# Conditioned block: attention, selective scan, feed-forward and LoRA experts

A Trainium2 kernel in raw Bass, and a series of changes to it. Each change is traced through the code, then its result is given.

The kernel runs 32 batches through layer norms with conditioning rows, four-group attention, a selective scan, a feed-forward part and routed LoRA experts. Each engine has its own program in one block and takes its steps from `ORDER`, turn by turn; `Signal` and `Batch` turn a per-batch count into an absolute semaphore wait. The scan has 64 entries per batch: Pool fills `state` slots, ScalarE writes decays into the three `pD` banks, VectorE scans, Pool or VectorE multiplies by C, and TensorE adds the results into `pY`. SP moves the B and C rows from `dbc` to `bc_d` in DRAM and broadcasts them unit by unit into the four slots of `bc`. Semaphore waits alone order the engines and the DMAs against one another.

## The inputs

The reference program's inputs, by name, type and shape:

~~~text
L0_attn_x: float32 [32, 512, 256]
L0_attn_ln1_w: float32 [256]
L0_attn_ln1_b: float32 [256]
L0_attn_ln2_w: float32 [256]
L0_attn_ln2_b: float32 [256]
L0_attn_q_w: float32 [256, 256]
L0_attn_q_b: float32 [256]
L0_attn_k_w: float32 [256, 256]
L0_attn_k_b: float32 [256]
L0_attn_v_w: float32 [256, 256]
L0_attn_v_b: float32 [256]
L0_attn_o_w: float32 [256, 256]
L0_attn_o_b: float32 [256]
L0_attn_in_proj_w: float32 [256, 1024]
L0_attn_conv_w: float32 [512, 4]
L0_attn_conv_b: float32 [512]
L0_attn_x_proj_w: float32 [512, 48]
L0_attn_dt_w: float32 [16, 512]
L0_attn_dt_b: float32 [512]
L0_attn_A_log: float32 [512, 16]
L0_attn_D_param: float32 [512]
L0_attn_ssm_out_w: float32 [512, 256]
L0_attn_mix_weight: float32 [256]
L0_attn_ffn_w1: float32 [256, 1024]
L0_attn_ffn_b1: float32 [1024]
L0_attn_ffn_w2: float32 [1024, 256]
L0_attn_ffn_b2: float32 [256]
L0_ffn_base_w: float32 [256, 256]
L0_ffn_base_b: float32 [256]
L0_ffn_lora_A: float32 [8, 256, 16]
L0_ffn_lora_B: float32 [8, 16, 256]
L0_ffn_router_w: float32 [8, 256]
L0_ffn_router_b: float32 [8]
L0_c: float32 [32, 256]
L0_wmod: float32 [256, 1536]
~~~

## The kernel

This version passes the check below. Parts that the changes do not touch are left out, as marked.

~~~python
from contextlib import ExitStack
import concourse.bass as bass
from concourse import mybir
ALU = mybir.AluOpType
ACT = mybir.ActivationFunctionType
F32 = mybir.dt.float32
BF16 = mybir.dt.bfloat16
AX_X = mybir.AxisListType.X
B, L, D = 32, 512, 256
P = 128
TB = L // P
KT = D // P
H, HD = 16, 16
G = 4
NG = H // G
DI = 2 * D
J = DI // P
N = 16
R = 16
K_CONV = 4
FF = 4 * D
FT = FF // P
E, LR = 8, 16
EPS = 1e-5
LORA_SCALE = 2.0
SOFTPLUS_CAP = 80.0
JP = 2
UNITS = N * J // JP
SCANS = UNITS * JP
PASSES = J // JP
PASS = SCANS // PASSES
BANKS = 3
DECAYS = 3
DECAY_BANK = [e % DECAYS for e in range(SCANS)]
if DECAYS == 3:
    DECAY_BANK[-1] = 1
RING = 8
BC_SLOTS = 4
POOL_C = [e for e in range(SCANS) if e % 8 == 7]
DVE_C = [e for e in range(SCANS) if e not in POOL_C]
Q_PART = [0, 0, 1, 1, 2, 0]
K_PART = [0, 1, 0, 1, 0, 2]
TERMS = len(Q_PART)
QK_LOADS = 7
QK_SET = [0, 1, 2, 1]
QK_ROWS = TERMS * HD
MASKED = -1e30
class Signal:
    def __init__(self, sem, per):
        self.sem, self.per = sem, per
class Batch:
    def __init__(self, reg, off):
        self.reg, self.off = reg, off
    @property
    def index(self):
        return self.off if self.reg is None else self.reg * 2 + self.off
    def next(self, n=1):
        return Batch(self.reg, self.off + n)
    def at(self, signal, n=None):
        n = signal.per if n is None else n
        fixed = self.off * signal.per + n
        return fixed if self.reg is None else self.reg * (2 * signal.per) + fixed
    def wait(self, engine, signal, n=None):
        engine.wait_ge(signal.sem, self.at(signal, n))
    def wait_last(self, engine, signal, n=None):
        n = signal.per if n is None else n
        if self.reg is None and self.off == 0:
            return
        engine.wait_ge(signal.sem, self.next(-1).at(signal, n))
class Bank:
    def __init__(self):
        self.last = None
    def fill(self, pe, b, freed_by, n):
        if self.last is not None:
            before, signal, count = self.last
            before.wait(pe, signal, count)
        self.last = b, freed_by, n
    def into_loop(self, reg):
        b, signal, n = self.last
        self.last = Batch(reg, b.off), signal, n
        self.entry = b.off, signal, n
    def out_of_loop(self, turns):
        b, signal, n = self.last
        assert self.entry == (b.off - 2, signal, n)
        self.last = Batch(None, b.off + turns - 2), signal, n
def adaln_block(nc: bass.Bass, d, out):
    ctx = ExitStack()
    with ctx:
        def sb(name, shape, dt=F32):
            return ctx.enter_context(nc.sbuf_tensor(name, shape, dt))
        def pb(name):
            return ctx.enter_context(nc.psum_tensor(name, [P, 512], F32))
        def sem(name):
            return ctx.enter_context(nc.semaphore(name))
        def sig(name, per):
            return Signal(sem(name), per)
        def dram(name, shape, dt=F32):
            return nc.dram_tensor(name, shape, dt).ap()
        mod_rows = dram("mod_rows", (B, 6 * D))
        mod_cols = dram("mod_cols", (B, P, 2 * KT))
        hres_d = dram("hres_d", (B, L, D))
        qk_d = dram("qk_d", (B, 2, 3, D, L), BF16)
        bc_d = dram("bc_d", (B, PASSES, 2 * N, L))
        ones_d = dram("ones_d", (2, G, L), BF16)
        w_in = sb("w_in", [P, KT, 2 * DI])
        w_qkv = sb("w_qkv", [P, 3, KT, D])
        w_o = sb("w_o", [P, KT, D])
        w_ssm = sb("w_ssm", [P, J, D])
        w_f1 = sb("w_f1", [P, KT, FF])
        w_f2 = sb("w_f2", [P, FT, D])
        w_xp = sb("w_xp", [P, J, P])
        w_dt = sb("w_dt", [P, DI])
        w_base = sb("w_base", [P, KT, D])
        w_la = sb("w_la", [P, KT, E * LR])
        w_lb = sb("w_lb", [P, D])
        w_rt = sb("w_rt", [P, KT, E])
        ident = sb("ident", [P, P])
        identb = sb("identb", [P, P], BF16)
        mask_qk = sb("mask_qk", [P, P], BF16)
        A = sb("A", [P, J, N])
        D_par = sb("D_par", [P, J])
        conv_w = sb("conv_w", [P, J, K_CONV])
        conv_b = sb("conv_b", [P, J])
        dt_b = sb("dt_b", [P, J])
        ln1 = sb("ln1", [P, 2, KT])
        ln2 = sb("ln2", [P, 2, KT])
        qkv_b = sb("qkv_b", [P, 3, KT])
# ... lines 128 to 138 left out
        state = sb("state", [P, RING, L])
        bc = sb("bc", [P, BC_SLOTS, 2, L])
        xt = sb("xt", [P, TB, D])
        ht = sb("ht", [P, TB, D])
        mod_a = sb("mod_a", [P, 2, D])
        xnT = sb("xnT", [P, KT, L])
        qkp = sb("qkp", [P, 3, L], BF16)
        dbc = sb("dbc", [P, L])
        qkf = dbc
        vt = sb("vt", [P, TB, H, HD + 1])
        qk_raw = ht[:].rearrange("p (n k) f -> p n k f", n=2)
        def stats_tiles(name):
            return (sb(name + "_st", [P, TB, 6]), sb(name + "_mv", [P, TB, 2]), sb(name + "_rs", [P, TB]))
        lns = [stats_tiles(f"ln{n}") for n in range(4)]
        REGION = 12288
        region = sb("region", [P, REGION])
        at = [0]
        def view(words, dt=F32):
            v = region[:, at[0]:at[0] + words]
            at[0] += words
            assert at[0] <= REGION
            return v if dt == F32 else v.bitcast(dt)
        Qs, Ks = [], []
        for s in range(3):
# ... lines 163 to 173 left out
        def gT(b):
            return scan_in[:, b.off % 2].rearrange("p a j t -> p (a j) t")
        def ygT(b):
            return dts[:, b.off % 2]
        def nrm(b):
            return us[:, b.off % 2, 0:2].rearrange("p a (t f) -> p (a t) f", f=D)
        def ax(b):
            return us[:, b.off % 2, 2].rearrange("p (t f) -> p t f", t=TB)
        def axT(b):
            return us[:, b.off % 2, 3]
# ... lines 184 to 205 left out
        top = sb("top", [P, TB, 8])
        keep = sb("keep", [P, TB, E])
        ew = top
        esum = sb("esum", [P, TB])
        pY = [pb(f"pY{t}") for t in range(TB // 2)]
        pD = [pb(f"pD{i}") for i in range(DECAYS)]
        pM = [pb(f"pM{m}") for m in range(BANKS)]
        w_loaded = sem("w_loaded")
        built = sem("built")
        pool_c, dve_c, act_c, pe_c = sem("pool_c"), sem("dve_c"), sem("act_c"), sem("pe_c")
        mod_stored, ones_stored, ones_in = sem("mod_stored"), sem("ones_stored"), sem("ones_in")
        x_in, moda_in = sig("x_in", 16), sig("moda_in", 16)
        bn = [sig(f"bn{n}", TB) for n in range(4)]
        mv = [sig(f"mv{n}", TB) for n in range(4)]
        ve = [sig(f"ve{n}", 1) for n in range(4)]
        rs = [sig(f"rs{n}", 1) for n in range(4)]
        n0 = sig("n0", TB)
        h_made = sig("h_made", 3)
        hres_out = sig("hres_out", 16)
        n1 = sig("n1", TB)
        xt_ps, xt_ok = sig("xt_ps", KT), sig("xt_ok", KT)
        qk_ps, qk_f, qk_s, qk_out = sig("qk_ps", 4), sig("qk_f", 4), sig("qk_s", 16), sig("qk_out", 64)
        v_ps, v_ok = sig("v_ps", 2), sig("v_ok", 2)
        xs_ps, xs_a, xs_c, xc_ok = sig("xs_ps", J), sig("xs_a", J), sig("xs_c", 3 * J), sig("xc_ok", 1)
        xp_ps, xp_ok, bc_out = sig("xp_ps", 1), sig("xp_ok", 1), sig("bc_out", 16 * PASSES)
        dt_ps, dt_x, dt_m, dt_e, dt_ok, u_ok = (sig("dt_ps", J), sig("dt_x", J), sig("dt_m", 1),
                                                sig("dt_e", 2), sig("dt_ok", 1), sig("u_ok", 2))
        xd_ok, d_done = sig("xd_ok", J), sig("d_done", PASSES)
        bc_in = [[sem(f"{row}_in{s}") for s in range(BC_SLOTS)] for row in "bc"]
        a_ok, b_ok, s_ok, p_ok, y_ok = (sig("a_ok", SCANS), sig("b_ok", SCANS), sig("s_ok", SCANS),
                                        sig("p_ok", len(DVE_C)), sig("y_ok", SCANS))
        pp_ok = sig("pp_ok", len(POOL_C))
        def product_after(e):
            return (pp_ok, POOL_C.index(e) + 1) if e in POOL_C else (p_ok, DVE_C.index(e) + 1)
        def decay_read_after(e):
            return (s_ok, e + 1) if e in POOL_C else product_after(e)
        z_ps, z_raw, z_ok = sig("z_ps", TB), sig("z_raw", TB), sig("z_ok", 1)
        qks_in = [sig(f"qks_in{s}", QK_SET.count(s) * QK_LOADS * 16) for s in range(3)]
        s_ps, mx_ok = sig("s_ps", 12 * NG), sig("mx_ok", 11 * NG)
        nm_ok, mr_ok, mrow_in = sig("nm_ok", NG), sig("mr_ok", 2 * NG), sig("mrow_in", 32 * NG)
        t_ps, p_exp, pv_ok = sig("t_ps", H * TB), sig("p_exp", H * TB), sig("pv_ok", NG * TB)
        o_ev, ot_ps, rd_ok, on_ok = sig("o_ev", NG), sig("ot_ps", NG), sig("rd_ok", NG), sig("on_ok", NG)
        at_ps, at_ok, op_ps, x1p_in, x1p_ok = (sig("at_ps", KT), sig("at_ok", KT), sig("op_ps", 2),
                                               sig("x1p_in", 16), sig("x1p_ok", 2))
        gated = sig("gated", PASSES * TB // 2)
        yt_ps, yt_ok, so_ps, x1_ok = sig("yt_ps", J), sig("yt_ok", J), sig("so_ps", 2), sig("x1_ok", 2)
        n2, h2_ps, h2_ok, x1b = sig("n2", TB), sig("h2_ps", KT), sig("h2_ok", KT), sig("x1b", 1)
        f1_ps, f1_raw, g_ok = sig("f1_ps", FT), sig("f1_raw", FT), sig("g_ok", 1)
        f2_ps, r_ok = sig("f2_ps", 2), sig("r_ok", 2)
        xr_in, modg_in, modf_in, x2_ok = sig("xr_in", 16), sig("modg_in", 32), sig("modf_in", 16), sig("x2_ok", 2)
        n3, h3_ps, h3_ok = sig("n3", TB), sig("h3_ps", KT), sig("h3_ok", KT)
        rt_ps, rt_c, ex_ok, ew_ok = sig("rt_ps", 1), sig("rt_c", 7), sig("ex_ok", 1), sig("ew_ok", 4)
        la_ps, ax_ok, axt_ps, axt_ok = sig("la_ps", 1), sig("ax_ok", 1), sig("axt_ps", 1), sig("axt_ok", 1)
        out_ps, o_sum, o_gb, o_fin, out_done = (sig("out_ps", 2), sig("o_sum", 2), sig("o_gb", 1),
                                                sig("o_fin", 1), sig("out_done", 16))
        block = ctx.enter_context(nc.Block())
        def last_of_attention(b, eng):
            b.wait(eng, op_ps)
        def drive(eng, order, step, banks=()):
            def turn(b, first, last):
                for name, shift in order:
                    if not (first and shift < 0 or last and shift > 0):
                        step(name, b.next(shift))
            for name, shift in order:
# ... lines 270 to 285 left out
        def parity(b):
            return b.off % 2
        @block.sync
        def _(sp):
            n_loads = [0]
            def load(dst, src):
                n_loads[0] += 1
                sp.dma_start(dst, src).then_inc(w_loaded, 16)
            sp.wait_ge(built, CLEARED)
            load(c_raw[0:B, :], d["c"])
            load(w_mod, d["wmod"].rearrange("(k p) n -> p k n", p=P))
# ... lines 297 to 309 left out
            load(conv_w[:], d["conv_w"].rearrange("(j p) k -> p j k", p=P))
            for row, name in ((ob_row, "o_b"), (f2b_row, "ffn_b2"), (bb_row, "base_b"), (rb_row, "router_b")):
                load(row[:], d[name].partition_broadcast(P))
            load(alpha, d["mix_weight"].partition_broadcast(P))
            with nc.allow_non_contiguous_dma(reason="small vectors, one element per partition"):
                load(w_xp[:, :, 0:R + 2 * N], d["x_proj_w"].rearrange("(j p) n -> p j n", p=P))
# ... lines 316 to 320 left out
                load(dt_b[:], d["dt_b"].rearrange("(j p) -> p j", p=P))
                load(f1_b[:], d["ffn_b1"].rearrange("(j p) -> p j", p=P))
                for n, w in enumerate(("w", "b")):
                    load(ln1[:, n], d["ln1_" + w].rearrange("(j p) -> p j", p=P))
                    load(ln2[:, n], d["ln2_" + w].rearrange("(j p) -> p j", p=P))
                load(qkv_b[:, 2], d["v_b"].rearrange("(j p) -> p j", p=P))
                for n, w in enumerate(("q", "k")):
                    for g in range(NG):
                        rows = slice(g % 2 * G * HD, (g % 2 + 1) * G * HD)
                        load(qkv_b[rows, n, g // 2:g // 2 + 1],
                             d[w + "_b"][g * G * HD:(g + 1) * G * HD].rearrange("(h r) -> r h", h=G))
            assert n_loads[0] == N_LOADS, n_loads[0]
            sp.wait_ge(dve_c, MODS_DONE)
            sp.dma_start(ones_d.rearrange("o h t -> o (h t)"), ones_b[0:2, :]).then_inc(ones_stored, 16)
            sp.wait_ge(ones_stored, 16)
            sp.dma_start(mod_rows, mods[0:B, :]).then_inc(mod_stored, 16)
            sp.dma_start(mod_cols.rearrange("b p c -> p b c"), mod_t).then_inc(mod_stored, 16)
            sp.wait_ge(mod_stored, 32)
            sp.wait_ge(dve_c, DVE_SETUP)
            for s in range(3):
                sp.dma_start(Ks[s][QK_ROWS:QK_ROWS + 2], ones_d).then_inc(ones_in, 16)
            def bc_row(b, k, row):
                slot = k % BC_SLOTS
                before, last = (b, k - BC_SLOTS) if k >= BC_SLOTS else (b.next(-1), k - BC_SLOTS + UNITS)
                if k % N == 0:
                    b.wait(sp, bc_out)
                if before.reg is not None or before.off >= 0:
                    for e in range(JP * last, JP * last + JP):
                        if row == 0:
                            before.wait(sp, b_ok, e + 1)
                        else:
                            before.wait(sp, *product_after(e))
                sp.dma_start(bc[:, slot, row], bc_d[b.index, k // N, row * N + k % N].partition_broadcast(P))\
                  .then_inc(bc_in[row][slot], 16)
            def step(name, b):
                if name[:2] in ("rb", "rc"):
                    bc_row(b, int(name[2:]), int(name[1] == "c"))
                elif name == "load":
                    b.wait_last(sp, hres_out)
                    b.wait_last(sp, h_made)
                    sp.dma_start(xt[:], d["x"][b.index].rearrange("(t p) f -> p t f", p=P)).then_inc(x_in.sem, 16)
                    sp.dma_start(mod_a[:].rearrange("p a f -> p (a f)"),
                                 mod_rows[b.index, 0:2 * D].partition_broadcast(P)).then_inc(moda_in.sem, 16)
                elif name == "l1a":
                    b.wait(sp, h_made)
                    sp.dma_start(hres_d[b.index].rearrange("(t p) f -> p t f", p=P), xt[:]).then_inc(hres_out.sem, 16)
                elif name[:2] == "qk":
                    n = int(name[2])
                    b.wait(sp, qk_s, 4 * n + 4)
                    sp.dma_start(qk_d[b.index, n // 2, :, (n % 2) * P:(n % 2 + 1) * P].rearrange("c p t -> p c t"),
                                 qkp[:]).then_inc(qk_out.sem, 16)
                elif name == "xp":
                    b.wait(sp, xp_ok)
                    for jp in range(PASSES):
                        sp.dma_start(bc_d[b.index, jp], dbc[R:R + 2 * N, :]).then_inc(bc_out.sem, 16)
                elif name[:2] == "ld":
                    g = int(name[2])
                    s = QK_SET[g]
                    if g == 0:
                        b.wait(sp, qk_out)
                    if g == 3:
                        b.wait(sp, t_ps, 2 * G * TB)
                    else:
                        b.wait_last(sp, t_ps, (4 if g == 1 else g + 1) * G * TB)
                    q_src, k_src = (qk_d[b.index, op, :, g * G * HD:(g + 1) * G * HD]
                                    .rearrange("c (r h) t -> c r (h t)", h=G) for op in range(2))
                    pair = 2 * HD
                    for part in range(2):
                        sp.dma_start(Qs[s][part * pair:(part + 1) * pair],
                                     q_src[part:part + 1].broadcast_to([2, HD, G * L])).then_inc(qks_in[s].sem, 16)
                        sp.dma_start(Ks[s][part * pair:(part + 1) * pair], k_src[0:2]).then_inc(qks_in[s].sem, 16)
                    sp.dma_start(Qs[s][2 * pair:2 * pair + HD], q_src[2]).then_inc(qks_in[s].sem, 16)
                    sp.dma_start(Qs[s][2 * pair + HD:3 * pair], q_src[0]).then_inc(qks_in[s].sem, 16)
                    sp.dma_start(Ks[s][2 * pair:3 * pair], k_src[0:3:2]).then_inc(qks_in[s].sem, 16)
                elif name[:2] == "mt":
                    g = int(name[2])
                    b.wait(sp, mr_ok, 2 * g + 2)
                    for part in range(2):
                        dst = Qs[QK_SET[g]][QK_ROWS + part:QK_ROWS + part + 1].rearrange("o h (q p) -> o (h q) p", p=P)
                        sp.dma_start(dst, mrow[:, part, :]).then_inc(mrow_in.sem, 16)
                elif name == "x1p":
                    b.wait_last(sp, x2_ok, 1)
                    b.wait(sp, hres_out)
                    sp.dma_start(x1[:], hres_d[b.index].rearrange("(t p) f -> p t f", p=P)).then_inc(x1p_in.sem, 16)
                elif name == "xr":
                    last_of_attention(b, sp)
                    b.wait(sp, at_ok)
                    b.wait_last(sp, o_fin)
                    b.wait_last(sp, h3_ok)
                    sp.dma_start(xr, d["x"][b.index].rearrange("(t p) f -> p t f", p=P)).then_inc(xr_in.sem, 16)
                    for a, col in ((0, 2), (1, 5)):
                        sp.dma_start(mod_g[:, a], mod_rows[b.index, col * D:(col + 1) * D].partition_broadcast(P))\
                          .then_inc(modg_in.sem, 16)
                    sp.dma_start(mod_f[:], mod_cols[b.index]).then_inc(modf_in.sem, 16)
                elif name == "put":
                    b.wait(sp, o_fin)
                    sp.dma_start(out[b.index].rearrange("(t p) f -> p t f", p=P), nrm(b)).then_inc(out_done.sem, 16)
            drive(sp, ORDER["SP"], step)
            sp.wait_ge(out_done.sem, 16 * B)
            sp.wait_ge(hres_out.sem, 16 * B)
            sp.wait_ge(qk_out.sem, 64 * B)
            sp.wait_ge(bc_out.sem, 16 * PASSES * B)
        @block.gpsimd
        def _(pool):
            count = [0]
            def link(ins):
                count[0] += 1
                ins.then_inc(pool_c, 1)
                pool.wait_ge(pool_c, count[0])
            for tile, value in ((c_raw, 0.0), (rt_raw, 0.0), (w_xp[:], 0.0), (w_dt[:], 0.0)):
                nc.gpsimd.memset(tile, value).then_inc(built, 1)
            nc.gpsimd.memset(eps4[:], EPS).then_inc(built, 1)
            nc.gpsimd.memset(mhalf4[:], -0.5).then_inc(built, 1)
            nc.gpsimd.memset(vt[:], 1.0).then_inc(built, 1)
            nc.gpsimd.memset(ones_b, 1.0).then_inc(built, 1)
            link(nc.gpsimd.memset(ident[:], 0.0))
            nc.gpsimd.affine_select(out=ident[:], in_=ident[:], compare_op=ALU.not_equal, fill=1.0,
                                    base=0, pattern=[[-1, P]], channel_multiplier=1).then_inc(built, 1)
            link(nc.gpsimd.memset(mask_f, 0.0))
            nc.gpsimd.affine_select(out=mask_f, in_=mask_f, compare_op=ALU.is_ge, fill=MASKED,
                                    base=0, pattern=[[-1, P]], channel_multiplier=1).then_inc(built, 1)
            def rstd(b, n):
                b.wait(pool, mv[n])
                nc.gpsimd.tensor_tensor(lns[n][2][:], lns[n][1][:, :, 1], eps4[:], ALU.add).then_inc(ve[n].sem, 1)
                b.wait(pool, ve[n])
                nc.gpsimd.tensor_tensor(lns[n][2][:], lns[n][2][:], mhalf4[:], ALU.pow).then_inc(rs[n].sem, 1)
            def row(ap):
                return ap.unsqueeze(1).broadcast_to([P, TB, D])
            def row_in(b, k, row):
                return Signal(bc_in[row][k % BC_SLOTS], 16 * UNITS // BC_SLOTS), 16 * (k // BC_SLOTS + 1)
            def times_c(b, e):
                slot = state[:, e % RING]
                b.wait(pool, s_ok, e + 1)
                b.wait(pool, *row_in(b, e // JP, 1))
                nc.gpsimd.tensor_tensor(slot, slot, bc[:, e // JP % BC_SLOTS, 1, :], ALU.mult).then_inc(pp_ok.sem, 1)
            def fill_state(b, e):
                k = e // JP
                if e == 0:
                    b.wait(pool, u_ok)
                b.wait(pool, *row_in(b, k, 0))
                if e >= RING:
                    b.wait(pool, y_ok, e - RING + 1)
                else:
                    b.wait_last(pool, y_ok, SCANS + e - RING + 1)
                nc.gpsimd.tensor_tensor(state[:, e % RING], us[:, parity(b), k // N * JP + e % JP, :],
                                        bc[:, k % BC_SLOTS, 0, :], ALU.mult).then_inc(b_ok.sem, 1)
            def step(name, b):
                if name[:4] == "fill":
                    fill_state(b, int(name[4:]))
                elif name[:2] == "pc":
                    times_c(b, int(name[2:]))
                elif name == "l0s":
                    rstd(b, 0)
                elif name == "l0a":
                    b.wait(pool, n0)
                    b.wait(pool, moda_in)
                    b.wait_last(pool, xt_ps)
                    nc.gpsimd.tensor_tensor(ht[:], xt[:], row(mod_a[:, 1, :]), ALU.mult).then_inc(h_made.sem, 1)
                elif name == "l0b":
                    b.wait(pool, h_made, 1)
                    nc.gpsimd.tensor_tensor(ht[:], ht[:], row(mod_a[:, 0, :]), ALU.add).then_inc(h_made.sem, 1)
                elif name == "l0c":
                    b.wait(pool, h_made, 2)
                    nc.gpsimd.tensor_tensor(xt[:], ht[:], row(ob_row[:]), ALU.add).then_inc(h_made.sem, 1)
                elif name == "l1s":
                    rstd(b, 1)
                elif name in ("u0", "u1"):
                    par = parity(b)
                    half = slice(int(name[1]) * J // 2, (int(name[1]) + 1) * J // 2)
                    b.wait(pool, dt_ok)
                    nc.gpsimd.tensor_tensor(us[:, par, half], dts[:, par, half], xc[:, half], ALU.mult)\
                      .then_inc(u_ok.sem, 1)
                elif name == "l2s":
                    rstd(b, 2)
                elif name == "f1_0":
                    b.wait(pool, n2)
                    nc.gpsimd.tensor_tensor(x1[:], x1[:], row(f2b_row[:]), ALU.add).then_inc(x1b.sem, 1)
                elif name == "x2":
                    b.wait(pool, r_ok)
                    b.wait(pool, modg_in)
                    b.wait(pool, xr_in)
                    nc.gpsimd.tensor_tensor(nrm(b), x1[:], row(mod_g[:, 0, :]), ALU.mult).then_inc(x2_ok.sem, 1)
                elif name == "x2b":
                    b.wait(pool, x2_ok, 1)
                    nc.gpsimd.tensor_tensor(xr, xr, nrm(b), ALU.add).then_inc(x2_ok.sem, 1)
                elif name == "l3s":
                    rstd(b, 3)
                elif name == "gb":
                    b.wait(pool, o_sum)
                    nc.gpsimd.tensor_tensor(nrm(b), nrm(b), row(mod_g[:, 1, :]), ALU.mult).then_inc(o_gb.sem, 1)
                elif name == "put":
                    b.wait(pool, o_gb)
                    nc.gpsimd.tensor_tensor(nrm(b), nrm(b), xr, ALU.add).then_inc(o_fin.sem, 1)
            pool.wait_ge(built, BUILT)
            drive(pool, ORDER["POOL"], step)
        @block.scalar
        def _(act):
# ... lines 518 to 522 left out
            act.activation(A[:], A[:], ACT.Copy, scale=-1.0).then_inc(act_c, 1)
            act.wait_ge(built, BUILT)
            act.wait_ge(act_c, 4)
            def decay(b, e):
                k = e // JP
                j, n = k // N * JP + e % JP, k % N
                if e == 0:
                    b.wait(act, dt_ok)
                scanned = (DECAY_BANK + DECAY_BANK[:e])[::-1].index(DECAY_BANK[e])
                if scanned < e:
                    b.wait(act, *decay_read_after(e - 1 - scanned))
                else:
                    b.wait_last(act, *decay_read_after(SCANS + e - 1 - scanned))
                act.activation(pD[DECAY_BANK[e]][:], dts[:, parity(b), j], ACT.Exp,
                               scale=A[:, j, n:n + 1]).then_inc(a_ok.sem, 1)
            def step(name, b):
# ... lines 539 to 549 left out
                elif name[:2] == "qk":
                    n = int(name[2])
                    b.wait(act, qk_ps, n + 1)
                    if n:
                        b.wait(act, qk_s, 4 * n)
                    else:
                        b.wait_last(act, qk_s)
                        b.wait_last(act, dt_ps)
                        b.wait_last(act, bc_out)
                    act.activation(qkf[:], pM[bank_of(name)][:], ACT.Identity, bias=qkv_b[:, n // 2, n % 2:n % 2 + 1])\
                       .then_inc(qk_f.sem, 1)
# ... lines 561 to 567 left out
                elif name[:3] in ("xs0", "xs1", "xs2", "xs3"):
                    j = int(name[2])
                    b.wait(act, xs_ps, j + 1)
                    b.wait_last(act, d_done, j // JP + 1)
                    act.activation(xc[:, j], pM[bank_of(name)][:], ACT.Identity, scale=conv_w[:, j, K_CONV - 1:K_CONV],
                                   bias=conv_b[:, j:j + 1]).then_inc(xs_a.sem, 1)
# ... lines 574 to 576 left out
                elif name == "xp":
                    b.wait(act, xp_ps)
                    b.wait(act, qk_s)
                    act.activation(dbc[:], pM[bank_of(name)][:], ACT.Copy).then_inc(xp_ok.sem, 1)
                elif name[:2] == "dt":
                    j = int(name[2])
# ... lines 583 to 601 left out
                elif name[:2] == "st":
                    g, kb, h = int(name[2]), int(name[4]), int(name[6])
                    n = L - kb * P
                    b.wait(act, t_ps, (g * TB + kb) * G + h + 1)
                    if h == 0:
                        if g * TB + kb >= 2:
# ... lines 608 to 612 left out
                elif name[:2] == "oe":
# ... lines 614 to 617 left out
                    else:
                        b.wait_last(act, o_fin)
                    act.activation(oT, pM[bank_of(f"pv{g}_0")][:], ACT.Copy).then_inc(o_ev.sem, 1)
                elif name[:2] == "ot":
                    k = int(name[2])
                    b.wait(act, at_ps, k + 1)
                    act.activation(aoT[:, k], pM[bank_of(name)][:], ACT.Identity, bias=qkv_b[:, 2, k:k + 1])\
                       .then_inc(at_ok.sem, 1)
                elif name[:2] == "yt":
                    j = int(name[2])
# ... lines 628 to 643 left out
                elif name[:3] == "h3t":
# ... lines 645 to 647 left out
                    act.activation(h2T[:, k], pM[bank_of(name)][:], ACT.Identity, scale=mod_f[:, KT + k:KT + k + 1],
                                   bias=mod_f[:, k:k + 1]).then_inc(h3_ok.sem, 1)
                elif name == "route2":
                    b.wait(act, rt_c)
# ... lines 652 to 657 left out
        def _(pe):
            pe.wait_ge(w_loaded, 16 * N_LOADS)
            pe.wait_ge(built, BUILT)
            pe.wait_ge(act_c, 3)
            n_pe = [0]
            def done(ins, read_by):
                n_pe[0] += 1
                ins.then_inc(pe_c, 1)
                pe.wait_ge(dve_c, read_by)
# ... lines 667 to 689 left out
            def next_bank(name, b, freed_by, n):
                banks[bank_of(name)].fill(pe, b, freed_by, n)
                return pM[bank_of(name)]
            def y_part(t, jj):
                at_ = t % 2 * JP * P + jj * P
                return pY[t // 2][:, at_:at_ + P]
            def skip_part(b, jp):
                b.wait(pe, xd_ok)
                if jp:
                    b.wait(pe, gated, jp * TB // 2)
                else:
                    b.wait_last(pe, gated)
                for t in range(TB):
                    for jj in range(JP):
                        ins = pe.matmul(y_part(t, jj), xc[:, jp * JP + jj, t * P:(t + 1) * P], ident[:],
                                        is_transpose=True, start=(t % 2 == 0 and jj == 0), stop=False,
                                        skip_group_check=True)
                ins.then_inc(d_done.sem, 1)
            def add(b, e):
                b.wait(pe, *product_after(e))
                for t in range(TB):
                    ins = pe.matmul(y_part(t, e % JP), state[:, e % RING, t * P:(t + 1) * P],
                                    ident[:], is_transpose=True, start=False,
                                    stop=(e % PASS >= PASS - JP), skip_group_check=True)
                ins.then_inc(y_ok.sem, 1)
            def turned(name, src, sig_, b, freed_by, n):
                ps = next_bank(name, b, freed_by, n)
                for t in range(TB):
                    ins = pe.transpose(ps[:, t * P:(t + 1) * P], src(t), ident[:])
                ins.then_inc(sig_.sem, 1)
            def probs_v(b, g, kb):
                if kb == 0:
                    b.wait(pe, v_ok)
                    next_bank(f"pv{g}_0", b, o_ev, g + 1)
                pO = pM[bank_of(f"pv{g}_0")]
                b.wait(pe, p_exp, (g * TB + kb + 1) * G)
                for h in range(G):
                    ins = pe.matmul(pO[32 * h:32 * h + HD + 1, kb * P:L], vt[:, kb, g * G + h, :],
                                    probs[kb % 2][:, h, 0:L - kb * P], start=(kb == 0), stop=(kb == TB - 1),
                                    skip_group_check=True)
                ins.then_inc(pv_ok.sem, 1)
            def step(name, b):
# ... lines 732 to 764 left out
                elif name == "xp":
                    b.wait(pe, xc_ok)
                    ps = next_bank(name, b, xp_ok, 1)
                    for j in range(J):
                        ins = pe.matmul(ps[:], w_xp[:, j, :], xc[:, j], start=(j == 0), stop=(j == J - 1))
                    ins.then_inc(xp_ps.sem, 1)
                elif name[:2] == "dt":
                    j = int(name[2])
                    b.wait(pe, xp_ok)
                    ps = next_bank(name, b, dt_x, j + 1)
                    pe.matmul(ps[:], w_dt[:, j * P:(j + 1) * P], dbc[:], start=True, stop=True)\
# ... lines 776 to 803 left out
                elif name[:2] == "st":
# ... lines 805 to 812 left out
                    pe.matmul(ps[:, 0:P], mask_qk[:], identb[:], start=False, stop=True,
                              skip_group_check=True).then_inc(t_ps.sem, 1)
                elif name[:2] == "on":
                    g = int(name[2])
# ... lines 817 to 822 left out
                elif name[:2] == "op":
                    n = int(name[2])
                    b.wait(pe, at_ok)
                    ps = next_bank(name, b, x1p_ok, n + 1)
                    for t in range(2):
# ... lines 828 to 869 left out
                elif name == "route":
                    b.wait(pe, h3_ok)
                    ps = next_bank(name, b, rt_c, 1)
                    for t in range(TB):
# ... lines 874 to 900 left out
        def _(dve):
            count = [0]
            def link(ins):
                count[0] += 1
                ins.then_inc(dve_c, 1)
                dve.wait_ge(dve_c, count[0])
            v = nc.vector
            dve.wait_ge(built, BUILT)
            dve.wait_ge(w_loaded, 16 * N_LOADS)
            dve.wait_ge(pe_c, 1)
# ... lines 911 to 948 left out
            def stats(b, n, src):
                st, mvt, _ = lns[n]
                for t in range(TB):
                    v.bn_stats(st[:, t, :], src[:, t, :]).then_inc(bn[n].sem, 1)
                b.wait(dve, bn[n])
                v.memset(held[:], 0.0)
                for t in range(TB):
                    v.bn_aggr(mvt[:, t, :], st[:, t, :]).then_inc(mv[n].sem, 1)
            def normalise(b, n, dst, src, sig_):
                _, mvt, rst = lns[n]
                b.wait(dve, rs[n])
                for t in range(TB):
                    v.tensor_scalar(dst[:, t, :], src[:, t, :], mvt[:, t, 0:1], rst[:, t:t + 1],
                                    ALU.subtract, ALU.mult).then_inc(sig_.sem, 1)
            def scan(b, e):
                b.wait(dve, b_ok, e + 1)
                b.wait(dve, a_ok, e + 1)
                decay, h = pD[DECAY_BANK[e]][:], state[:, e % RING]
                v.tensor_tensor_scan(h if e in POOL_C else decay, decay, h, 0.0, ALU.mult, ALU.add)\
                 .then_inc(s_ok.sem, 1)
            def times_c(b, e):
                slot = e // JP % BC_SLOTS
                b.wait(dve, s_ok, e + 1)
                b.wait(dve, Signal(bc_in[1][slot], 16 * UNITS // BC_SLOTS), 16 * (e // JP // BC_SLOTS + 1))
                v.tensor_tensor(state[:, e % RING], pD[DECAY_BANK[e]][:], bc[:, slot, 1, :], ALU.mult)\
                 .then_inc(p_ok.sem, 1)
            def step(name, b):
# ... lines 976 to 984 left out
                elif name == "l1s":
                    b.wait(dve, h_made, 2)
                    stats(b, 1, ht)
                elif name == "l1a":
                    b.wait(dve, h_made)
                    normalise(b, 1, ht, ht, n1)
                elif name[:2] == "qk":
# ... lines 992 to 1073 left out
                elif name in ("gate0", "gate1"):
                    jp = int(name[4])
                    b.wait(dve, y_ok, (jp + 1) * PASS)
                    b.wait(dve, z_ok)
                    for n in range(TB // 2):
# ... lines 1079 to 1145 left out
MAX_FILLS = ([(3, [h]) for h in range(G)] + [(2, [h]) for h in range(G)]
             + [(1, [0, 1]), (1, [2, 3]), (0, [0, 1, 2, 3])])
N_LOADS = 41
CLEARED = 4
BUILT = 10
MODS_READY = 16
MODS_DONE = MODS_READY + 1
DVE_SETUP = MODS_DONE + 10 + BANKS
def parse(text):
    return [(name.lstrip("+-"), {"-": -1, "+": 1}.get(name[0], 0)) for name in text.split()]
ORDER = {engine: parse(text) for engine, text in {
# ... lines 1157 to 1214 left out
PLACE = {}
# ... lines 1216 to 1232 left out
def bank_of(name):
    return PLACE[name]
_INS = ["x", "ln1_w", "ln1_b", "ln2_w", "ln2_b", "q_w", "q_b", "k_w", "k_b", "v_w", "v_b", "o_w", "o_b",
        "in_proj_w", "conv_w", "conv_b", "x_proj_w", "dt_w", "dt_b", "A_log", "D_param", "ssm_out_w",
        "mix_weight", "ffn_w1", "ffn_b1", "ffn_w2", "ffn_b2"]
_INS = {**{n: "L0_attn_" + n for n in _INS},
        **{n: "L0_ffn_" + n for n in ("base_w", "base_b", "lora_A", "lora_B", "router_w", "router_b")},
        "c": "L0_c", "wmod": "L0_wmod"}
def kernel(**inputs):
# ... lines 1242 to 1247 left out
    for name, full in _INS.items():
        a = _np.ascontiguousarray(inputs[full])
        arrays[f"in_{name}_dram"] = a
        args[name] = nc.dram_tensor(f"in_{name}_dram", a.shape, _mybir.dt.from_np(a.dtype), kind="ExternalInput").ap()
    out = nc.dram_tensor("out_dram", (B, L, D), _mybir.dt.float32, kind="ExternalOutput").ap()
# ... lines 1253 to 1256 left out
~~~

## The check

Each version is built for the chip and then run in the instruction-level simulator with its race detector on. The run must end, and the outputs must be finite and agree with the reference within bounds. A version can fail by a data race (a PSUM bank conflict among them), a semaphore race, a deadlock, NaN or inf, wrong values, a read of memory that it has not written, or a refusal by the build. The simulator fills memory that was never written with NaN and refuses most reads of bytes that still belong to an earlier tile.

## Change 1, to the kernel above

~~~diff
--- before.py
+++ after.py
@@ -343,7 +343,7 @@
                 slot = k % BC_SLOTS
                 before, last = (b, k - BC_SLOTS) if k >= BC_SLOTS else (b.next(-1), k - BC_SLOTS + UNITS)
                 if k % N == 0:
-                    b.wait(sp, bc_out)
+                    b.wait(sp, bc_out, 16 * (k // N + 1))
                 if before.reg is not None or before.off >= 0:
                     for e in range(JP * last, JP * last + JP):
                         if row == 0:
~~~

The change makes `bc_row` wait, at the first unit of each pass, for 16 counts of `bc_out` per pass reached instead of the batch's full count. Two things are to be checked: whether `bc_out` at 16 means that all of `bc_d` for the first pass has landed, and whether every read of the second pass's rows follows the full count.

In `xp`, SP issues two stores back to back, into `bc_d[b.index, 0]` and `bc_d[b.index, 1]`. Each copies the 32 partitions `dbc[R:R + 2 * N, :]` and carries `.then_inc(bc_out.sem, 16)`, so a batch has 16 * PASSES = 32 counts. At k = 0 the new wait asks batch 0 for 16.

The Trainium skill's DMA page states that each SDMA engine carrying a transfer posts its own +1 after its own data. With 32 rows there are 16 engines, two rows each. Nothing stands between the stores, so both can be in flight. Eight engines that have finished both stores post 16, while the other eight still owe their rows of the first. A count of 16 therefore does not mean that the first copy has landed.

At k = 16 the wait is 16 * (1 + 1) = 32, every increment of both stores, so that wait is complete. Unit 0 decides: its row 0 of `bc_d[b.index, 0]` is read behind a wait that increments of either store can meet. This is a semaphore race, and stale rows can reach `bc`.

Verdict: it fails with a semaphore race.

Result: the version failed with a semaphore race.

~~~text
SemaphoreRace: SP (I-128) waits for semaphore $145 bc_out >= 16, which can be met by SP (I-117) (incremented it to 16) and also by SP (I-118) (incremented it to 32): on hardware the wait may pass after either.
~~~

## Change 2, to the kernel above

~~~diff
--- before.py
+++ after.py
@@ -357,7 +357,6 @@
                     bc_row(b, int(name[2:]), int(name[1] == "c"))
                 elif name == "load":
                     b.wait_last(sp, hres_out)
-                    b.wait_last(sp, h_made)
                     sp.dma_start(xt[:], d["x"][b.index].rearrange("(t p) f -> p t f", p=P)).then_inc(x_in.sem, 16)
                     sp.dma_start(mod_a[:].rearrange("p a f -> p (a f)"),
                                  mod_rows[b.index, 0:2 * D].partition_broadcast(P)).then_inc(moda_in.sem, 16)
~~~

The change removes the wait on the previous batch's `h_made` from the `load` step, which then waits only on `hres_out`. Two things are to be checked: whether the previous batch's `hres_out` implies that all its accesses to `xt` are finished, and whether it also implies that Pool's reads of `mod_a` in `l0a` and `l0b` are finished before the new rows land.

`hres_out` is raised in SP's `l1a`, by one DMA a batch that reads `xt[:]`. Directly before that DMA stands `b.wait(sp, h_made)`, the full three counts of the same batch. The third count is Pool's `l0c`, which writes `xt`; the first is `l0a`, which reads it after `n0`. `load` of batch b waits for 16 * b counts of `hres_out`. Batch b's own store cannot supply any of them, since its `h_made` needs the rows that this `load` brings. The full count therefore means that the store of batch b - 1 is complete, and with it the last use of `xt` that it waited for.

`mod_a[:, 1, :]` is read by `l0a` and `mod_a[:, 0, :]` by `l0b`, which raise `h_made` to 1 and 2 on completion. `l0b` waits for count 1 and `l0c` for count 2, so a count of 3 covers both reads. SP had seen that 3 before issuing the store whose 16 counts `load` waits for.

The removed wait named a count already reached at that point; the new rows of `mod_a` still land after both reads.

Verdict: it passes the check.

Result: the version passed the check.

## Change 3, to the kernel above

~~~diff
--- before.py
+++ after.py
@@ -342,14 +342,12 @@
             def bc_row(b, k, row):
                 slot = k % BC_SLOTS
                 before, last = (b, k - BC_SLOTS) if k >= BC_SLOTS else (b.next(-1), k - BC_SLOTS + UNITS)
-                if k % N == 0:
-                    b.wait(sp, bc_out)
                 if before.reg is not None or before.off >= 0:
-                    for e in range(JP * last, JP * last + JP):
-                        if row == 0:
-                            before.wait(sp, b_ok, e + 1)
-                        else:
-                            before.wait(sp, *product_after(e))
+                    e = JP * last + JP - 1
+                    if row == 0:
+                        before.wait(sp, b_ok, e + 1)
+                    else:
+                        before.wait(sp, *product_after(e))
                 sp.dma_start(bc[:, slot, row], bc_d[b.index, k // N, row * N + k % N].partition_broadcast(P))\
                   .then_inc(bc_in[row][slot], 16)
             def step(name, b):
~~~

The change removes the `bc_out` wait from `bc_row` and makes slot reuse wait only for the last scan of the slot's previous unit instead of both. Two things are to be checked: whether each read of `bc_d` is still ordered after the stores that fill it, and whether `product_after` for a unit's last scan implies that its other scan's product has finished reading `bc`.

The stores that fill `bc_d` are issued in SP's `xp`, two DMAs of 16 `bc_out` counts each; the readers are the DMAs of `bc_row` on the same queue. For batch 0 and k = 0, `before` is `b.next(-1)`, with `off` of -1 and no register, so the guarded waits are skipped too. The step that reads `bc_d[b.index, 0, 0]` now has no wait. SP's `step` names `bc_out` only as the increment in `xp`, and `sp.wait_ge(bc_out.sem, 16 * PASSES * B)` comes after `drive`. The Trainium skill's DMA page states that sharing a queue or engine does not order a read after an earlier DMA's write; only the full completion count does. Unit 0 can read the row before the store has written it.

For slot reuse, `b_ok` counts fills in order, so the later scan's count includes the earlier one's. In unit 3, scan 7 is in `POOL_C`: `product_after(7)` is `pp_ok` 1, which VectorE's product of scan 6 does not raise. Unit 7 is the first to rest on that. Unit 0's read of `bc_d` comes sooner and is a data race.

Verdict: it fails with a data race.

Result: the version failed with a data race.

~~~text
RaceCondition: Single-core race (core 0)
READ(bc_d) without proper synchronization with prior op WRITE(bc_d) that updates bc_out to 16, but this READ only waited on bc_out >= 0. Both are SDMA packets (numbered per (queue, engine) ring, over the whole run, in the order their producers registered them): prior is packets on HWDGE queue of SP (qSPDynamicHW) engines 0,1,2,3,4,5,6,7,8,9,10,11,12,13,14,15 (#54 on engine 0); current is packets on HWDGE queue of SP (qSPDynamicHW) engines 0,1,2,3,4,5,6,7,8,9,10,11,12,13,14,15 (#63 on engine 0): the two DMAs spray these bytes over their engines differently (or the simulator does not know which  [cut]
[cut]
~~~
